# A change to a kernel

A Trainium2 kernel in raw Bass. Each change is traced through the code before it is run; then its result is given, and at the end why.

## The inputs

The reference program's inputs, by name, type and shape:

~~~text
x: float32 [4, 512, 256]
ctx_1024: float32 [4, 64, 256]
L0_attn_lambdas: float32 [6, 1, 1, 256]
L0_attn_k_A: float32 [256, 64]
L0_attn_k_B: float32 [64, 256]
L0_attn_g_A: float32 [256, 128]
L0_attn_g_B: float32 [128, 256]
L0_attn_w_A: float32 [256, 64]
L0_attn_w_B: float32 [64, 256]
L0_attn_w_miu: float32 [1, 1, 256]
L0_attn_a_A: float32 [256, 64]
L0_attn_a_B: float32 [64, 256]
L0_attn_a_time: float32 [1, 1, 256]
L0_attn_x_A: float32 [256, 192]
L0_attn_x_B: float32 [6, 32, 256]
L0_attn_x_miu: float32 [1, 1, 256]
L0_attn_x_time: float32 [4, 64]
L0_attn_gn_gamma: float32 [256]
L0_attn_gn_beta: float32 [256]
L0_attn_rW: float32 [256, 256]
L0_attn_kW: float32 [256, 256]
L0_attn_vW: float32 [256, 256]
L0_attn_oW: float32 [256, 256]
L0_xattn_Wq: float32 [16, 256, 16]
L0_xattn_bq: float32 [16, 16]
L0_xattn_Wk: float32 [16, 256, 16]
L0_xattn_bk: float32 [16, 16]
L0_xattn_Wv: float32 [16, 256, 16]
L0_xattn_bv: float32 [16, 16]
L0_xattn_Wo: float32 [256, 256]
L0_xattn_bo: float32 [256]
L0_ffn_Wg: float32 [256, 8]
L0_ffn_bg: float32 [8]
L0_ffn_W1: float32 [8, 256, 1024]
L0_ffn_W2: float32 [8, 256, 1024]
L0_ffn_W3: float32 [8, 1024, 256]
L1_attn_in_proj_w: float32 [4, 256, 1024]
L1_attn_conv_w: float32 [4, 512, 4]
L1_attn_conv_b: float32 [4, 512]
L1_attn_x_proj_w: float32 [4, 512, 48]
L1_attn_dt_proj_w: float32 [4, 16, 512]
L1_attn_dt_proj_b: float32 [4, 512]
L1_attn_A_log: float32 [4, 512, 16]
L1_attn_D: float32 [4, 512]
L1_attn_out_proj_w: float32 [4, 512, 256]
L1_attn_ln_w: float32 [4, 256]
L1_attn_ln_b: float32 [4, 256]
L1_xattn_fm_w: float32 [16, 16]
L1_xattn_fm_b: float32 [16]
L1_xattn_fc_w: float32 [256, 512]
L1_xattn_fc_b: float32 [256]
L1_ffn_ln1_g: float32 [256]
L1_ffn_ln1_b: float32 [256]
L1_ffn_w1: float32 [1024, 256]
L1_ffn_b1: float32 [1024]
L1_ffn_ln2_g: float32 [1024]
L1_ffn_ln2_b: float32 [1024]
L1_ffn_w2: float32 [256, 1024]
L1_ffn_b2: float32 [256]
~~~

## The kernel

This version passes the check below. Parts that the changes do not touch are left out, as marked.

~~~python
from contextlib import ExitStack
import numpy as np
import concourse.bass as bass
from concourse import mybir
F32 = mybir.dt.float32
BF16 = mybir.dt.bfloat16
U32 = mybir.dt.uint32
I32 = mybir.dt.int32
ALU = mybir.AluOpType
ACT = mybir.ActivationFunctionType
AX = mybir.AxisListType
ds, ts = bass.ds, bass.ts
P = 128
B, T, D = 4, 512, 256
TOK = B * T
NT = TOK // P
TPB = T // P
DC = D // P
LN_EPS = 1e-5
class Steps:
    def __init__(self, sem, names, before=0):
        self.sem, self.names, self.next, self.before = sem, names.split(), 0, before
# ... lines 23 to 27 left out
    def at(self, name, turn=0):
        return self.sem, (turn + self.before) * len(self.names) + self.names.index(name) + 2
# ... lines 30 to 34 left out
    def sb(name, shape, dt=F32):
        return ctx.enter_context(nc.sbuf_tensor(name, shape, dt))
# ... lines 37 to 41 left out
def hold(eng, m, at):
    eng.wait_ge(*at)
    eng.sem_inc(m.passed, 1)
# ... lines 45 to 52 left out
    sb, pb, sem = memory(nc, ctx)
    m = Shared()
    m.x = sb("x", [P, NT, D])
    m.ident = sb("ident", [P, P])
# ... lines 57 to 64 left out
    sb, pb, sem = memory(nc, ctx)
# ... lines 66 to 74 left out
    at = np.arange(width)
    out[:, at, :, at] = vectors.transpose(2, 0, 1)
    return out
def layout(inputs):
# ... lines 79 to 92 left out
    a["xattn_WoT"] = np.ascontiguousarray(a["L0_xattn_Wo"].T.reshape(16, 16, D).transpose(1, 0, 2).reshape(D, D))
    a["feature_map"] = np.ascontiguousarray(np.tile(a["L1_xattn_fm_w"].T, (8, 1)))
    a["feature_bias"] = np.ascontiguousarray(np.tile(a["L1_xattn_fm_b"], 8).reshape(P, 1))
    a["feature_bias_row"] = np.ascontiguousarray(np.tile(a["L1_xattn_fm_b"], 16))
    a["feature_out"] = np.ascontiguousarray(a["L1_xattn_fc_w"].T)
    for n in ("w1", "w2"):
        a[f"ffn_{n}_transposed"] = np.ascontiguousarray(a[f"L1_ffn_{n}"].T)
# ... lines 100 to 104 left out
def shape_constants():
    s, t = np.arange(P)[:, None] % 32, np.arange(32)[None, :]
    masks = []
    for w in (32, 16, 8):
        same = (s // w == t // w) & (s % w < w // 2) & (t % w >= w // 2)
        masks.append(np.stack([same, same], 1))
    same = s // 4 == t // 4
    masks.append(np.stack([same & (s < t), same & (s <= t)], 1))
    level = np.stack(masks, 1)
    level = np.repeat(level[:, :, None], 2, axis=2).reshape(P, 4, P)
    return {
        "carry_bound": np.tile(np.where((np.arange(NT) % TPB == TPB - 1)[:, None], 0.0, [[-3.4e38, 3.4e38]]).astype(np.float32), (P, 1, 1)),
        "up_to": np.triu(np.ones((P, P), np.float32)),
        "first_tile": np.tile((np.arange(NT) != 0).astype(np.float32), (P, 8, 1)),
# ... lines 119 to 125 stand in the diff
LN_VECTOR, LN_SCALAR = "lnstats lnmean lneps lnrstd lnout", "lnsqrt"
class ln_buffers:
    def __init__(self, sb, name, n):
        self.n = n
        self.stats, self.mv = sb(f"{name}_stats", [P, n, 6]), sb(f"{name}_mv", [P, n, 2])
        self.sd, self.rstd = sb(f"{name}_sd", [P, n]), sb(f"{name}_rstd", [P, n])
def ln_vector(nc, v, m, dve, act, turn, ln, src, dst, eps=LN_EPS, pre="ln"):
    ln_statistics(nc, v, m, dve, turn, ln, src, eps, pre)
    ln_normalise(nc, v, dve, act, turn, ln, src, dst, pre)
def ln_statistics(nc, v, m, dve, turn, ln, src, eps=LN_EPS, pre="ln"):
    hold(v, m, dve.done(turn))
    for i in range(ln.n):
        s = nc.vector.bn_stats(ln.stats[:, i, :], src(i))
    s.then_inc(*dve(pre + "stats"))
    hold(v, m, dve.at(pre + "stats", turn))
# ... lines 141 to 145 left out
def ln_normalise(nc, v, dve, act, turn, ln, src, dst, pre="ln"):
# ... lines 147 to 149 left out
    for i in range(ln.n):
        s = nc.vector.tensor_scalar(dst(i), src(i), ln.mv[:, i, 0:1], ln.rstd[:, i:i + 1], ALU.subtract, ALU.mult)
# ... lines 152 to 162 left out
H1, N1 = 4, 64
CH = 32
NCH = P // CH
# ... lines 166 to 168 left out
def rwkv_features(nc, g, m):
    with ExitStack() as ctx:
        sb, pb, sem = memory(nc, ctx)
# ... lines 172 to 196 left out
        bank = [pb(f"rf_p{i}", [P, 512]) for i in range(8)]
        mix_in, mixed_in, rw_in, kv_in, ag_in = (sem(f"rf_{n}_in") for n in ("mix", "mixed", "rw", "kv", "ag"))
        ready = sem("rf_ready")
        signal = lambda name, steps: Steps(sem(f"rf_{name}"), steps, 2)
# ... lines 201 to 219 left out
        with nc.Block() as block:
            @block.sync
            def _(sp):
# ... lines 223 to 225 left out
                def chunks(n):
                    return g[n].rearrange("(c p) n -> p c n", p=P)
                xB = g["L0_attn_x_B"].rearrange("a k n -> (a k) n")
                rows(0)
                sp.dma_start(m.ident[:, :], g["identity"]).then_inc(m.consts_in, 16)
                sp.dma_start(vec[:, :], g["rwkv_columns"]).then_inc(mix_in, 16)
                sp.dma_start(xA[:, :, :], chunks("L0_attn_x_A")).then_inc(mix_in, 16)
                sp.dma_start(xB0[:, :], xB[0:P, :]).then_inc(mixed_in, 16)
                sp.dma_start(xB1[:, :], xB[P:192, :]).then_inc(mixed_in, 16)
                sp.dma_start(wT["rW"][:, :, :], chunks("rW_transposed")).then_inc(rw_in, 16)
                sp.dma_start(lowA["w"][:, :, :], chunks("L0_attn_w_A")).then_inc(rw_in, 16)
                sp.dma_start(lowB["w"][:, :], g["L0_attn_w_B"]).then_inc(rw_in, 16)
                sp.dma_start(lowA["k"][:, :, :], chunks("L0_attn_k_A")).then_inc(kv_in, 16)
                sp.dma_start(wT["kW"][:, :, :], chunks("kW_transposed")).then_inc(kv_in, 16)
                sp.dma_start(lowB["k"][:, :], g["L0_attn_k_B"]).then_inc(kv_in, 16)
                sp.dma_start(wT["vW"][:, :, :], chunks("vW_transposed")).then_inc(kv_in, 16)
                rows(1)
                for n in "ag":
                    sp.dma_start(lowA[n][:, :, :], chunks(f"L0_attn_{n}_A")).then_inc(ag_in, 16)
# ... lines 245 to 250 left out
            def _(v):
# ... lines 252 to 313 left out
                def bonus(b):
                    v.wait_ge(*pe_t.at("bonus", b))
                    tsc(m.bonus[:, TPB * b:TPB * b + TPB, :], bank[3][:, 0:TPB * H1].rearrange("p (t h) -> p t h", t=TPB), -1.0, None, ALU.mult).then_inc(*dve_t("bonus"))
# ... lines 317 to 339 left out
            def _(a):
# ... lines 341 to 365 left out
                for b in range(B):
# ... lines 367 to 387 left out
                    for h in range(2):
                        a.wait_ge(*pe.at(f"pv{h}", b))
                        nc.scalar.activation(m.v[:, TPB * b + 2 * h:TPB * b + 2 * h + 2, :], bank[h][:, :].rearrange("p (t n) -> p t n", t=2), ACT.Copy).then_inc(*act(f"v{h}"))
                    a.wait_ge(*pe.at("pa1", b))
                    nc.scalar.activation(low[0:64, :], bank[2][0:64, :], ACT.Copy).then_inc(*act("la"))
# ... lines 393 to 403 left out
                    for h in range(2):
                        a.wait_ge(*pe.at(f"pg{2 + h}", b))
                        nc.scalar.activation(m.g[:, TPB * b + 2 * h:TPB * b + 2 * h + 2, :], bank[h][:, :].rearrange("p (t n) -> p t n", t=2), ACT.Copy).then_inc(*act(f"g{h}"))
# ... lines 407 to 524 left out
def rwkv_scan(nc, g, m):
    LEVELS = [(32, 15), (16, 7), (8, 3), (4, 1)]
    NL = len(LEVELS)
    W2 = DC * P
    HP = range(DC)
    with ExitStack() as ctx:
        sb, pb, sem = memory(nc, ctx)
        dif = sb("rs_dif", [P, NL + 3, W2])
        Ep, Em = sb("rs_Ep", [P, NL + 2, W2]), sb("rs_Em", [P, NL + 1, W2])
        left = sb("rs_left", [P, NL, 2, W2])
        right = sb("rs_right", [P, NL, 2, W2])
        base = sb("rs_base", [P, 3, W2])
        rt = sb("rs_rt", [P, 2, DC, P])
        Eend = sb("rs_Eend", [P, 2, DC * NCH])
# ... lines 539 to 558 stand in the diff
        each = lambda name: " ".join(f"{name}{h}" for h in heads) + " "
        pe = signal("tensor", "tr " + each("lv") + each("q") + " ".join(f"n{h}{k}" for k in range(5) for h in heads) + " rp mn y1")
# ... lines 561 to 567 stand in the diff
        def flat(arr, it):
            return arr[:, ds(it, 1), :, :].rearrange("p o c n -> p (o c n)")
        def later(ap, l):
            width = LEVELS[l][0]
            ap = ap.rearrange("p k (g w) -> p k g w", w=width)
            return ap[:, :, :, width // 2:] if l < LAST else ap
        def level_out(h, l):
            width, n = LEVELS[l][0], 2 * CH if l < LAST else 4 * CH
            return bank[h][:, l * 2 * CH:l * 2 * CH + n].rearrange("p (k g w) -> p k g w", k=4, g=CH // width)
        def rt_of(it):
            return rt[:, ds(it % 2, 1), :, :].rearrange("p o c n -> p (o c) n")
# ... lines 579 to 604 stand in the diff
                def factors(j):
                    a.wait_ge(*dvf.at("dif", j))
                    nc.scalar.activation(Ep[:, :, :], dif[:, 0:NL + 2, :], ACT.Exp).then_inc(*acf("ep"))
                    nc.scalar.activation(Em[:, :, :], dif[:, 2:NL + 3, :], ACT.Exp, scale=-1.0).then_inc(*acf("em"))
                def state_y(it):
                    a.wait_ge(*pes.at("y", it))
                    y = m.y[:, ds(it, 1), :, :].rearrange("p o c (x i) -> p (o c) x i", x=2)
                    for odd, bk in ((0, bank[7]), (1, bank[4])):
                        i = nc.scalar.activation(y[:, :, odd, :], bk[:, 0:P].rearrange("p (c i) -> p c i", c=DC), ACT.Copy)
                    i.then_inc(*acs("y"))
                def body(it, state=True, following=True):
                    a.wait_ge(*pe.at("tr", it))
                    a.wait_ge(*pool.at(f"xa{H1 - 1}", it - 1))
                    nc.scalar.activation(tm[:, 0:2, :], bank[2][:, :].rearrange("p (x n) -> p x n", x=2), ACT.Copy)
                    nc.scalar.activation(tm[:, 2, :], bank[3][:, 0:W2], ACT.Copy).then_inc(*act("tm"))
                    if state:
# ... lines 621 to 632 stand in the diff
                    for q in range(NCH):
                        i = nc.scalar.activation(NN[:, q, :, :], bank[q][:, 0:W2].rearrange("p (h x i) -> p h x i", h=DC, x=2)[:, :, 1, :], ACT.Copy)
                    i.then_inc(*act("nn"))
                factors(0)
                body(0, state=False)
                with a.Fori(1, NT - 1) as it:
                    body(it)
                body(NT - 1, following=False)
                state_y(NT - 1)
            @block.vector
# ... lines 643 to 649 stand in the diff
                for h in heads:
                    nc.vector.memset(full(Ac[h]), 0.0)
                def decay(j):
                    c = dif[:, 1, :]
                    v.wait_ge(*acf.at("em", j - 1))
                    v.wait_ge(*dvf.turns(j))
                    nc.vector.tensor_tensor_scan(c, reset[:, :], flat(m.w, j), 0.0, ALU.mult, ALU.add).then_inc(*dvf("cum"))
                    v.wait_ge(*dvf.at("cum", j))
                    nc.vector.tensor_tensor(dif[:, 0, :], c, flat(m.w, j), ALU.subtract)
                    for row, (width, ref) in enumerate(LEVELS + [(CH, CH - 1)]):
                        cg = c.rearrange("p (n w) -> p n w", w=width)
                        i = nc.vector.tensor_tensor(dif[:, 2 + row, :].rearrange("p (n w) -> p n w", w=width), cg,
                                                    cg[:, :, ref:ref + 1].broadcast_to([P, W2 // width, width]), ALU.subtract)
                    i.then_inc(*dvf("dif"))
                def wide(arr, j, n=W2):
                    return arr[:, ds(j, 1), :, :].rearrange("p o c n -> p o (c n)")[:, :, W2 - n:].broadcast_to([P, NL, n])
                def left_factors(j):
                    v.wait_ge(*acf.at("em", j))
                    v.wait_ge(*pe.at(f"lv{H1 - 1}", j - 1))
                    stt(left[:, :, 0, 1:], Ep[:, 2:, 0:W2 - 1], MAX_FACTOR, wide(m.a, j, W2 - 1), ALU.min, ALU.mult)
# ... lines 670 to 673 left out
                def base_factors(j):
                    nc.vector.tensor_tensor(base[:, AT, :], Ep[:, 0, :], flat(m.a, j), ALU.mult)
                    nc.vector.tensor_tensor(base[:, BT, :], Em[:, NL, :], flat(m.b, j), ALU.mult)
                    nc.vector.tensor_tensor(base[:, KT, :], Em[:, NL, :], flat(m.kk, j), ALU.mult)
                    v.wait_ge(*dve.at("rp", j - 2))
                    nc.vector.tensor_tensor(rt_of(j).rearrange("p c n -> p (c n)"), Ep[:, 1, :], flat(m.r, j), ALU.mult).then_inc(*dvf("base"))
                    v.wait_ge(*dve.at("mt", j - 2))
                    nc.vector.tensor_copy(Eend[:, ds(j % 2, 1), :].rearrange("p o n -> p (o n)"),
                                          Ep[:, 1, :].rearrange("p (n w) -> p n w", w=CH)[:, :, CH - 1]).then_inc(*dvf("end"))
                def state_step(it, q):
# ... lines 684 to 686 left out
                    for po in (0, N1):
                        i = nc.vector.tensor_tensor(S[po:po + N1, q + 1, :, :], bank[5 + po // N1][po:po + N1, 0:P].rearrange("p (c i) -> p c i", c=DC),
                                                    NN[po:po + N1, q, :, :], ALU.add)
                    i.then_inc(*dvs(f"s{q}"))
                def carry(it):
                    v.wait_ge(*pes.at("y", it))
                    v.wait_ge(*dvs.at(f"s{NCH - 1}", it))
                    at = lambda k: bound[:, ds(it, 1), k:k + 1].rearrange("p o n -> p (o n)")
                    nc.vector.tensor_scalar(S[:, 0, :, :], S[:, NCH, :, :], at(0), at(1), ALU.max, ALU.min).then_inc(*dvs("carry"))
                def body(it, state=True, following=True):
                    for h in heads:
                        if state:
                            state_step(it - 1, h)
# ... lines 700 to 706 stand in the diff
                                                      later(levelmask[:, l, :].rearrange("p (k t) -> p k t", k=4), l), level_out(h, l)).then_inc(*dve(f"ac{h}{l}"))
                    if state:
                        carry(it - 1)
# ... lines 710 to 717 stand in the diff
                    v.wait_ge(*pes.at("y", it - 1))
                    nc.vector.tensor_tensor(RT[:, :, :], bank[4][:, 0:W2].rearrange("p (c n) -> p c n", c=DC), rt_of(it), ALU.add).then_inc(*dve("rp"))
                    if following:
                        left_factors(it + 1)
                        right_factors(it + 1)
                        base_factors(it + 1)
                    v.wait_ge(*pe.at("mn", it))
                    for q in range(NCH):
                        for hp in HP:
                            n = hp * NCH + q
                            i = stt(MT[:, q, hp, :], eye64[:, :], Eend[:, ds(it % 2, 1), n:n + 1].rearrange("p o n -> p (o n)"),
                                    bank[q][:, hp * P:hp * P + N1], ALU.mult, ALU.add)
# ... lines 730 to 735 left out
                with v.Fori(1, NT - 1) as it:
                    body(it)
                body(NT - 1, following=False)
                for q in range(NCH):
                    state_step(NT - 1, q)
                carry(NT - 1)
            @block.tensor
# ... lines 743 to 750 stand in the diff
                def state_step(it, q):
                    hold(t, m, dvs.at(f"s{q - 1}", it) if q else dvs.at("carry", it - 1))
                    for h in heads:
                        hp, po = half[h]
                        i = mm(bank[5 + h % 2][po:po + N1, hp * N1:(hp + 1) * N1], MT[po:po + N1, q, hp, :], S[po:po + N1, q, hp, :], start=True, stop=True)
                    i.then_inc(*pes(f"s{q}"))
                def state_y(it):
                    for h in heads:
                        hp, po = half[h]
                        for q in range(NCH):
                            s = slice(CH * q, CH * q + CH)
                            i = mm(y_out(h)[s, :], RT[po:po + N1, hp, s], S[po:po + N1, q, hp, :], start=False, stop=h >= 2)
                    i.then_inc(*pes("y"))
                def levels(h):
                    hp, po = half[h]
                    for l in range(NL):
                        for bk in range(2):
                            for q in range(NCH):
                                at = hp * P + CH * q
                                i = mm(level_out(h, l)[CH * q:CH * q + CH, 2 * bk:2 * bk + 2], right[po:po + N1, l, bk, at:at + CH],
                                       later(left[po:po + N1, l, :, at:at + CH], l), start=True, stop=True)
                    i.then_inc(*pe(f"lv{h}"))
                def body(it, state=True):
                    hold(t, m, dvf.at("end", it))
                    hold(t, m, dve.at("mt", it - 1))
                    hold(t, m, act.at("nn", it - 1))
                    for x in range(3):
                        for hp in HP:
                            i = nc.tensor.transpose(bank[2 + x // 2][:, (x % 2) * W2 + hp * P:(x % 2) * W2 + hp * P + P], base[:, x, hp * P:(hp + 1) * P], m.ident[:, :])
                    i.then_inc(*pe("tr"))
                    for h in heads:
                        if state:
                            state_step(it - 1, h)
                        if h == 2:
                            hold(t, m, act.at("tm", it))
                        levels(h)
                    if state:
                        state_y(it - 1)
                    t.wait_ge(*pool.at("vs", it))
# ... lines 790 to 814 stand in the diff
                        for h in heads:
                            hp, po = half[h]
                            hc = slice(h * N1, (h + 1) * N1)
                            o = bank[q][po:po + N1, hp * P:(hp + 1) * P]
                            mm(o[:, 0:N1], W[h][s, :], tm[s, BT, hc], start=True, stop=True)
                            mm(o[:, N1:], tm[s, BT, hc], U[h][s, :], start=True, stop=False)
                            i = mm(o[:, N1:], tm[s, KT, hc], vs[s, hc], start=False, stop=True)
                    i.then_inc(*pe("mn"))
                    t.wait_ge(*dve.at("rp", it))
# ... lines 824 to 831 stand in the diff
                    body(it)
                hold(t, m, dve.at("mt", NT - 1))
                for q in range(NCH):
                    state_step(NT - 1, q)
                state_y(NT - 1)
def rwkv_output(nc, g, m):
    with ExitStack() as ctx:
        sb, pb, sem = memory(nc, ctx)
        oWT = sb("ro_oWT", [P, DC, D])
        gamma, beta = sb("ro_gamma", [P, D]), sb("ro_beta", [P, D])
        NG = TPB * H1
# ... lines 843 to 846 left out
        bank = [pb(f"ro_p{i}", [P, 512]) for i in range(4)]
        weights_in = sem("ro_weights_in")
        signal = lambda name, steps: Steps(sem(f"ro_{name}"), steps, 1)
# ... lines 850 to 852 left out
        with nc.Block() as block:
# ... lines 854 to 859 left out
            def _(po):
                begin(po, pool)
                po.wait_ge(weights_in, 48)
                with po.Fori(0, B) as b:
# ... lines 864 to 870 left out
                    nc.gpsimd.tensor_tensor(full(vb), full(vb), beta[:, :].rearrange("p (o n) -> p o n", o=1).broadcast_to([P, TPB, D]), ALU.add).then_inc(*pool("beta"))
            @block.vector
            def _(v):
# ... lines 874 to 876 left out
                def gated(b):
# ... lines 878 to 883 left out
                    tt(full(z), full(z), gamma[:, :].rearrange("p (o n) -> p o n", o=1).broadcast_to([P, TPB, D]), ALU.mult).then_inc(*dve_z("gamma"))
# ... lines 885 to 934 left out
def cross_attention(nc, g, m):
# ... lines 936 to 939 left out
    with ExitStack() as ctx:
        sb, pb, sem = memory(nc, ctx)
        W = {n: sb(f"ca_W{n}", [P, DC, D]) for n in "qkv"}
# ... lines 943 to 960 left out
        bank = [pb(f"ca_p{i}", [P, 512]) for i in range(8)]
        context_in, weights_in = sem("ca_context_in"), sem("ca_weights_in")
        us = range(UN)
        signal = lambda name, steps: Steps(sem(f"ca_{name}"), steps, 1)
# ... lines 965 to 970 left out
        with nc.Block() as block:
            @block.sync
            def _(sp):
# ... lines 974 to 979 left out
                for dst, src in loads:
                    sp.dma_start(dst, src).then_inc(weights_in, 16)
            n_loads = 16 * 8
            @block.gpsimd
            def _(po):
# ... lines 985 to 990 left out
                def body(b, following=True):
                    for u in us:
# ... lines 993 to 995 left out
                        nc.gpsimd.tensor_tensor(A[:, u % NE, :, :], E[:, u % NE, :, :],
                                                sm[:, u % NE, :].rearrange("p (h o) -> p h o", o=1).broadcast_to([P, HC, SK]), ALU.mult).then_inc(*pool_u(f"nm{u}"))
# ... lines 998 to 1004 left out
            def _(a):
                begin(a, act_h, act_u, act_t)
                def copy_x(b):
# ... lines 1008 to 1011 left out
                    nc.scalar.activation(cT[:, :, :], bank[2][:, 0:D].rearrange("p (c n) -> p c n", c=DC), ACT.Copy).then_inc(*act_h("xT"))
# ... lines 1013 to 1020 left out
                def body(b, tail=True, following=True):
                    def at(u):
                        a.wait_ge(*pe_u.at(f"at{u}", b))
                        tl, c = u // DC, u % DC
                        nc.scalar.activation(aT[:, c, :, tl * P:(tl + 1) * P], bank[6 + u % 2][:, :].rearrange("p (j n) -> p j n", j=NPAIR), ACT.Copy).then_inc(*act_u(f"at{u}"))
# ... lines 1026 to 1051 left out
            def _(v):
# ... lines 1053 to 1055 left out
                def head(b):
# ... lines 1057 to 1066 left out
                    tt(full(Vbd), vv[:, :].rearrange("p (j x k) -> p j x k", j=H2 // 2, x=2),
                       m.headsum[:, :].rearrange("p (o x k) -> p o x k", o=1, k=1).broadcast_to([P, H2 // 2, 2, K2]), ALU.mult).then_inc(*dve_h("vbd"))
                def finish(b):
# ... lines 1070 to 1076 left out
                    tt(xv, xv, bo[:, :].rearrange("p (o n) -> p o n", o=1).broadcast_to([P, TPB, D]), ALU.add).then_inc(*dve_t("bo"))
                    x = lambda i: m.x[:, ds(TPB * b + i, 1), :].rearrange("p o n -> p (o n)")
                    ln_vector(nc, v, m, dve_t, act_t, b, ln, x, x)
                def body(b, tail=True):
                    def wide(t, u):
                        return t[:, u % NE, :].rearrange("p (h o) -> p h o", o=1).broadcast_to([P, HC, SK])
                    def sums(u):
                        v.wait_ge(*act_u.at(f"ex{u}", b))
                        nc.vector.tensor_reduce(sm[:, u % NE, :], E[:, u % NE, :, :], AX.X, ALU.add).then_inc(*dve_u(f"sm{u}"))
                        v.wait_ge(*dve_u.at(f"sm{u}", b))
                        nc.vector.reciprocal(sm[:, u % NE, :], sm[:, u % NE, :]).then_inc(*dve_u(f"rc{u}"))
                    for u in us:
                        v.wait_ge(*pe_u.at(f"sc{u}", b))
                        s = bank[4 + u % 2][:, :].rearrange("p (h s) -> p h s", h=HC)
                        nc.vector.tensor_reduce(mx[:, u % NE, :], s, AX.X, ALU.max).then_inc(*dve_u(f"mx{u}"))
# ... lines 1092 to 1107 left out
            def _(t):
# ... lines 1109 to 1118 left out
                def projections(b):
# ... lines 1120 to 1124 left out
                    product(nc, bank[3][:, 0:D], [(cT[:, c, :], W["v"][:, c, :]) for c in range(DC)]).then_inc(*pe_h("qkv"))
                def body(b, following=True):
                    def at(u):
                        t.wait_ge(*pool_u.at(f"nm{u}", b))
                        if u == 0:
                            t.wait_ge(*dve_t.at("res", b - 1))
                        if u >= 2:
                            t.wait_ge(*act_u.at(f"at{u - 2}", b))
                        for j in range(NPAIR):
                            i = nc.tensor.transpose(bank[6 + u % 2][:, j * P:(j + 1) * P], A[:, u % NE, 2 * j:2 * j + 2, :].rearrange("p h s -> p (h s)"), m.ident[:, :])
                        i.then_inc(*pe_u(f"at{u}"))
# ... lines 1136 to 1175 left out
    sb, pb, sem = memory(nc, ctx)
# ... lines 1177 to 1183 left out
def expert_weights(sp, g, m, e, buf):
    for dst, name in ((m.W12[buf][0], "L0_ffn_W1"), (m.W12[buf][1], "L0_ffn_W2"), (m.W3[buf], "L0_ffn_W3")):
        sp.dma_start(full(dst), g[name][ds(e, 1), :, :].rearrange("o (c p) n -> p (o c) n", p=P)).then_inc(m.w_in[buf], 16)
def moe_route(nc, g, m):
    with ExitStack() as ctx:
        sb, pb, sem = memory(nc, ctx)
# ... lines 1190 to 1200 left out
        before, seq = sb("mr_before", [P, E8, NT]), sb("mr_seq", [P, NT, E8])
# ... lines 1202 to 1204 left out
        bank = [pb(f"mr_p{i}", [P, 512]) for i in range(4)]
# ... lines 1206 to 1214 left out
        with nc.Block() as block:
            @block.sync
            def _(sp):
                for dst, src in ((full(Wg), g["L0_ffn_Wg"].rearrange("(c p) n -> p c n", p=P)), (full(bg), g["L0_ffn_bg"].partition_broadcast(P)),
                                 (full(upto), g["up_to"]), (full(first), g["first_tile"]), (full(expert), g["expert_number"])):
                    sp.dma_start(dst, src).then_inc(weights_in, 16)
                sp.wait_ge(m.zeroed, 1)
                sp.dma_start(m.rows_in.rearrange("(t p) n -> p t n", p=P),
                             m.zero[:, :].rearrange("p (o n) -> p o n", o=1).broadcast_to([P, SLOTS // P, D])).then_inc(m.rows_zero, 16)
# ... lines 1224 to 1262 left out
            def _(v):
# ... lines 1264 to 1267 left out
                with v.Fori(0, B) as b:
                    turn_free(v, m, b, act)
                    v.wait_ge(*pe.at("lg", b))
                    tt(logits[:, ds(TPB * b, TPB), :], bank[2][:, 0:TPB * E8].rearrange("p (t e) -> p t e", t=TPB),
                       bg[:, :].rearrange("p (o e) -> p o e", o=1).broadcast_to([P, TPB, E8]), ALU.add).then_inc(*dve("lg"))
# ... lines 1273 to 1305 left out
                nc.vector.tensor_reduce(full(pos), full(pick), AX.X, ALU.add).then_inc(*dve2("pos"))
# ... lines 1307 to 1325 left out
def moe_experts(nc, g, m):
# ... lines 1327 to 1329 left out
    with ExitStack() as ctx:
        sb, pb, sem = memory(nc, ctx)
# ... lines 1332 to 1338 left out
        bank = [pb(f"me_p{i}", [P, 512]) for i in range(8)]
# ... lines 1340 to 1352 left out
        with nc.Block() as block:
# ... lines 1354 to 1379 left out
            def _(a):
# ... lines 1381 to 1389 left out
                for n in ns:
# ... lines 1391 to 1404 left out
                    nc.scalar.activation(buf[0:CT[2][1], 2, :], bank[7][0:CT[2][1], 0:D], ACT.Copy).then_inc(*act("o"))
# ... lines 1406 to 1464 left out
        sb, pb, sem = memory(nc, ctx)
# ... lines 1466 to 1474 left out
SU, CU = DSTATE // SPLIT, 2
NBUF, NBC = 4, 3
def mamba(nc, g, m):
# ... lines 1478 to 1481 left out
    with ExitStack() as ctx:
        sb, pb, sem = memory(nc, ctx)
        scratch = nc.dram_tensor("mamba_BC", [TURNS, 2 * DSTATE, T], F32, kind="Internal").ap()
# ... lines 1485 to 1508 left out
        bank = [pb(f"mb_p{i}", [P, 512]) for i in range(2)]
# ... lines 1510 to 1515 left out
        each = lambda *names: " ".join(f"{n}{c}" for c in ms for n in names)
        per = lambda *names: " ".join(f"{n}{k}{c}" for k in us for c in "ab" for n in names)
        signal = lambda name, steps, before=2: Steps(sem(f"mb_{name}"), steps, before)
# ... lines 1519 to 1537 left out
        def tiles(turn, i=0, n=TPB):
# ... lines 1539 to 1544 left out
        with nc.Block() as block:
            @block.sync
            def _(sp):
# ... lines 1548 to 1560 left out
                def load_bc(k, it):
                    e = k % HALF
                    src = scratch[it:it + 1, :, :].rearrange("o (x n) t -> (o x) n t", x=2)[:, SU * e:SU * (e + 1), :].partition_broadcast(P)
                    sp.dma_start(full(buffer(k, it)), src).then_inc(bc_in[(UN * it + k) % NBC], 16)
# ... lines 1565 to 1567 left out
                for dst, src in ((full(A), g["L1_attn_A_log"].rearrange("l (c p) n -> p (l c) n", p=P)),
                                 (full(colv), g["mamba_columns"])):
                    sp.dma_start(dst, src).then_inc(all_in, 16)
# ... lines 1571 to 1666 left out
            def _(a):
# ... lines 1668 to 1674 left out
                def copy_u(j, c):
# ... lines 1676 to 1678 left out
                    av(upad[:, c, DCONV - 1:], bank[c % 2][:, :], ACT.Copy).then_inc(*acf(f"u{c}"))
# ... lines 1680 to 1689 left out
                def copy_pr(j):
                    a.wait_ge(*ppf.at("pr", j))
                    a.wait_ge(bc_out, 16 * j)
                    av(pr[:, :], bank[0][0:DTR + 2 * DSTATE, :], ACT.Copy).then_inc(*acf("pr"))
# ... lines 1694 to 1715 left out
                def inputs(it, half):
                    kb, tb = before(half * HALF, it, 1)
                    a.wait_ge(*pof.at("du", it))
                    for c, part in enumerate("ab"):
                        a.wait_ge(*dvs.at(f"bx{kb}{part}", tb))
                        av(du[c][:, :], poly[:, half * CU + c, :], ACT.Copy).then_inc(*acd(f"du{half}{part}"))
# ... lines 1722 to 1899 left out
            def _(t):
                mm = nc.tensor.matmul
# ... lines 1902 to 1933 left out
                def rate(j, cs):
                    for c in cs:
                        t.wait_ge(*acf.at(f"d{c - 2}" if c >= 2 else "pr", j))
                        mm(bank[1 - c % 2][:, :], dt_w[:, c * P:(c + 1) * P], pr[0:DTR, :], start=True, stop=True).then_inc(*ppf(f"d{c}"))
# ... lines 1938 to 1993 left out
def feature_attention(nc, g, m):
# ... lines 1995 to 1999 left out
    with ExitStack() as ctx:
        sb, pb, sem = memory(nc, ctx)
# ... lines 2002 to 2019 left out
        bank = [pb(f"fa_p{i}", [P, 512]) for i in range(8)]
        context_in, weights_in, negated, mapped = sem("fa_context_in"), sem("fa_weights_in"), sem("fa_negated"), sem("fa_mapped")
        us = range(UN)
        signal = lambda name, steps: Steps(sem(f"fa_{name}"), steps, 2)
# ... lines 2024 to 2029 left out
        with nc.Block() as block:
            @block.sync
            def _(sp):
# ... lines 2033 to 2037 left out
                for dst, src in loads:
                    sp.dma_start(dst, src).then_inc(weights_in, 16)
# ... lines 2040 to 2042 left out
            def _(po):
                begin(po, pool_u)
                for b in range(B):
                    for u in us:
# ... lines 2047 to 2049 left out
                        nc.gpsimd.tensor_tensor(A[:, u % NE, :, :], E[:, u % NE, :, :],
                                                sm[:, u % NE, :].rearrange("p (h o) -> p h o", o=1).broadcast_to([P, HC, SK]), ALU.mult).then_inc(*pool_u(f"nm{u}"))
            @block.scalar
            def _(a):
                av = nc.scalar.activation
                begin(a, act_h, act_u, act_t, m.ws_a)
                def copy_x(j):
# ... lines 2057 to 2060 left out
                    av(cT[:, :, :], bank[2][:, 0:D].rearrange("p (c n) -> p c n", c=DC), ACT.Copy).then_inc(*act_h("xT"))
# ... lines 2062 to 2085 left out
                for b in range(B):
                    more = b + 1 < B
                    def at(u):
                        if u == 0:
                            a.wait_ge(*pe_t.at("o", b - 2))
                        a.wait_ge(*pe_u.at(f"at{u}", b))
                        tl, c = u // DC, u % DC
                        av(aT[:, b % 2, c, :, tl * P:(tl + 1) * P], bank[6 + u % 2][:, :].rearrange("p (j n) -> p j n", j=NPAIR), ACT.Copy).then_inc(*act_u(f"at{u}"))
# ... lines 2094 to 2114 left out
            def _(v):
# ... lines 2116 to 2119 left out
                tt(full(F), fm[:, :].rearrange("p (o e) -> p o e", o=1).broadcast_to([P, HC, K2]),
                   hmask[:, :].rearrange("p (h o) -> p h o", o=1).broadcast_to([P, HC, K2]), ALU.mult).then_inc(mapped, 1)
# ... lines 2122 to 2146 left out
                def finish(b):
                    v.wait_ge(*dve_t.at("res", b))
                    xv = m.x[:, TPB * b:TPB * b + TPB, :]
                    tt(xv, xv, fcb[:, :].rearrange("p (o n) -> p o n", o=1).broadcast_to([P, TPB, D]), ALU.add).then_inc(*dve_t("fcb"))
# ... lines 2151 to 2156 left out
                for b in range(B):
# ... lines 2158 to 2160 left out
                    def sums(u):
                        v.wait_ge(*act_u.at(f"ex{u}", b))
                        nc.vector.tensor_reduce(sm[:, u % NE, :], E[:, u % NE, :, :], AX.X, ALU.add).then_inc(*dve_u(f"sm{u}"))
                        v.wait_ge(*dve_u.at(f"sm{u}", b))
                        nc.vector.reciprocal(sm[:, u % NE, :], sm[:, u % NE, :]).then_inc(*dve_u(f"rc{u}"))
                    for u in us:
                        v.wait_ge(*pe_u.at(f"sc{u}", b))
                        s = bank[4 + u % 2][:, :].rearrange("p (h s) -> p h s", h=HC)
                        nc.vector.tensor_reduce(mx[:, u % NE, :], s, AX.X, ALU.max).then_inc(*dve_u(f"mx{u}"))
# ... lines 2170 to 2242 left out
                    def at(u):
                        t.wait_ge(*pool_u.at(f"nm{u}", b))
                        t.wait_ge(*(act_u.at(f"at{u - 2}", b) if u >= 2 else act_u.at(f"at{UN - 2 + u}", b - 1)))
                        for j in range(NPAIR):
                            i = nc.tensor.transpose(bank[6 + u % 2][:, j * P:(j + 1) * P], flat(A[:, u % NE, 2 * j:2 * j + 2, :]), m.ident[:, :])
                        i.then_inc(*pe_u(f"at{u}"))
# ... lines 2249 to 2276 left out
    sb, pb, sem = memory(nc, ctx)
# ... lines 2278 to 2284 left out
def weight_loads(sp, g, m):
    for dst, name in ((m.w1, "ffn_w1_transposed"), (m.w2, "ffn_w2_transposed")):
        sp.dma_start(full(dst), g[name].rearrange("(c p) n -> p c n", p=P)).then_inc(m.w_in, 16)
# ... lines 2288 to 2316 left out
def quantised_ffn(nc, g, m):
    with ExitStack() as ctx:
        sb, pb, sem = memory(nc, ctx)
# ... lines 2320 to 2331 left out
        bank = [pb(f"qf_p{i}", [P, 512]) for i in range(4)]
# ... lines 2333 to 2336 left out
        each = lambda *names: " ".join(f"{n}{q}" for q in tl for n in names)
        groups = lambda *names: " ".join(f"{n}{q}" for n in names for q in tl)
        signal = lambda name, steps: Steps(sem(f"qf_{name}"), steps, 2)
# ... lines 2340 to 2348 left out
        row = lambda n, w: rows[n][:, :].rearrange("p (o n) -> p o n", o=1).broadcast_to([P, TPB, w])
# ... lines 2350 to 2353 left out
        with nc.Block() as block:
            @block.sync
            def _(sp):
                def vectors(landed, names):
                    for n, src in names:
                        sp.dma_start(full(rows[n]), g[f"L1_ffn_{src}"].partition_broadcast(P)).then_inc(landed, 16)
# ... lines 2360 to 2366 left out
            def _(a):
# ... lines 2368 to 2372 left out
                def first_half(j):
# ... lines 2374 to 2378 left out
                    av(h1T[:, :, :].rearrange("p c t -> p (c t)"), tbank[0][:, :], ACT.Copy).then_inc(*act1("h1T"))
# ... lines 2380 to 2395 left out
                def copies(b):
                    for q in tl:
                        a.wait_ge(*pe2.at(f"h2T{q}", b))
                        a.wait_ge(*pe2.at(f"o{q}", b - 1))
                        av(h2T[:, q, :, :].rearrange("p c t -> p (c t)"), tbank[q % 2][:, :], ACT.Copy).then_inc(*acth(f"h2T{q}"))
# ... lines 2401 to 2423 left out
            def _(v):
# ... lines 2425 to 2437 left out
                def affine(dve, j, src, h, mean, inverse, gain, offset):
                    v.wait_ge(*dve.at("rstd", j))
                    for q in tl:
                        stt(h(q), src(q), mean[:, q, 0:1], gain, ALU.subtract, ALU.mult).then_inc(*dve(f"g{q}"))
# ... lines 2442 to 2444 left out
                def largest(dve, j, h, sc):
                    v.wait_ge(*dve.at(f"n{TPB - 1}", j))
                    nc.vector.tensor_reduce(sc["max"][:, :], h, AX.X, ALU.max, apply_absolute_value=True).then_inc(*dve("max"))
# ... lines 2448 to 2531 left out
                nc.vector.tensor_copy(identb[:, :], m.ident[:, :]).then_inc(ident_made, 1)
# ... lines 2533 to 2625 left out
~~~

## The check

Each version is built for the chip and then run in the instruction-level simulator with its race detector on. The run must end, and the outputs must be finite and agree with the reference within bounds. A version can fail by a data race, a semaphore race, a deadlock, NaN or inf, wrong values, a read of memory that it has not written, or a refusal by the build. The simulator fills memory that was never written with NaN and refuses most reads of bytes that still belong to an earlier tile.

## Change 1, to the kernel above

~~~diff
--- before.py
+++ after.py
@@ -119,7 +119,6 @@
         "expert_number": np.tile(np.arange(8, dtype=np.float32), (P, NT, 1)),
         "head_mask": (np.arange(P)[:, None] // 16 == np.arange(8)[None]).astype(np.float32),
         "level_masks": np.ascontiguousarray(level.astype(np.uint32)),
-        "block_mask": np.repeat((np.arange(P)[:, None] // 32 == np.arange(4)[None]).astype(np.float32)[:, :, None], 32, 2),
         "chunk_reset": np.tile((np.arange(256) % 32 != 0).astype(np.float32), (P, 1)),
         "eye_twice": np.tile(np.eye(64, dtype=np.float32), (2, 1)),
     }
@@ -539,20 +538,19 @@
         tm = sb("rs_tm", [P, 3, W2])
         vs = sb("rs_vs", [P, W2])
         Ac = [sb(f"rs_Ac{h}", [P, 2, 2, CH]) for h in range(H1)]
-        Abd = [sb(f"rs_Abd{h}", [P, 4, P]) for h in range(H1)]
-        PQX = [sb(f"rs_PQX{h}", [P, 3 * P]) for h in range(H1)]
+        PQ = [sb(f"rs_PQ{h}", [P, 2, CH]) for h in range(H1)]
+        X = [sb(f"rs_X{h}", [P, 2, N1]) for h in range(H1)]
         RT = sb("rs_RT", [P, DC, P])
         MT, NN = sb("rs_MT", [P, NCH, DC, N1]), sb("rs_NN", [P, NCH, DC, N1])
         S = sb("rs_S", [P, NCH + 1, DC, N1])
         levelmask = sb("rs_levelmask", [P, NL, 4 * CH], U32)
-        blockmask = sb("rs_blockmask", [P, NCH, CH])
         reset = sb("rs_reset", [P, W2])
         zeros = sb("rs_zeros", [P, P])
         bound = sb("rs_bound", [P, NT, 2])
         eye64 = sb("rs_eye64", [P, N1])
         bank = [pb(f"rs_p{i}", [P, 512]) for i in range(8)]
         AT, BT, KT = range(3)
-        BA, BR, KA, KR = range(4)
+        BA, BR, KA, KR = ((x, y) for x in range(2) for y in range(2))
         heads = range(H1)
         LAST = NL - 1
         signal = lambda name, steps: Steps(sem(f"rs_{name}"), steps, 1)
@@ -561,7 +559,7 @@
         dve = signal("vector", " ".join(f"ac{h}{l}" for h in heads for l in range(NL)) + " "
                      + " ".join(f"x{h}{k}" for k in range(5) for h in heads) + " rp mt")
         act = signal("scalar", "tm " + each("q") + " ".join(f"n{h}{k}" for k in range(4) for h in heads) + " nn")
-        pool = signal("pool", "vs " + each("xa") + each("bd"))
+        pool = signal("pool", "vs " + each("xa"))
         dvf, acf = signal("vector_f", "cum dif left right base end"), signal("scalar_f", "ep em")
         pes, dvs, acs = signal("tensor_s", "s0 s1 s2 s3 y"), signal("vector_s", "s0 s1 s2 s3 carry"), signal("scalar_s", "y")
         masks_in = sem("rs_masks_in")
@@ -579,26 +577,19 @@
         with nc.Block() as block:
             @block.sync
             def _(sp):
-                for dst, src in ((levelmask, g["level_masks"]), (blockmask, g["block_mask"]), (reset, g["chunk_reset"]),
+                for dst, src in ((levelmask, g["level_masks"]), (reset, g["chunk_reset"]),
                                  (eye64, g["eye_twice"]), (bound, g["carry_bound"])):
                     sp.dma_start(full(dst), src).then_inc(masks_in, 16)
             @block.gpsimd
             def _(po):
                 begin(po, pool)
-                po.wait_ge(masks_in, 80)
+                po.wait_ge(masks_in, 64)
                 with po.Fori(0, NT) as it:
                     hold(po, m, pe.at("y1", it - 1))
                     nc.gpsimd.tensor_copy(vs[:, :], m.v[:, ds(it, 1), :].rearrange("p o n -> p (o n)")).then_inc(*pool("vs"))
                     hold(po, m, act.at("tm", it))
                     for h in heads:
-                        nc.gpsimd.tensor_copy(PQX[h][:, 2 * P:2 * P + N1], tm[:, AT, h * N1:(h + 1) * N1]).then_inc(*pool(f"xa{h}"))
-                    for h in heads:
-                        po.wait_ge(*dve.at(f"ac{h}{LAST}", it))
-                        nc.gpsimd.tensor_tensor(
-                            Abd[h][:, :, :].rearrange("p m (q t) -> p m q t", q=NCH),
-                            Ac[h][:, :, :, :].rearrange("p x y (o t) -> p (x y) o t", o=1).broadcast_to([P, 4, NCH, CH]),
-                            blockmask[:, :, :].rearrange("p (o q) t -> p o q t", o=1).broadcast_to([P, 4, NCH, CH]),
-                            ALU.mult).then_inc(*pool(f"bd{h}"))
+                        nc.gpsimd.tensor_copy(X[h][:, 0, :], tm[:, AT, h * N1:(h + 1) * N1]).then_inc(*pool(f"xa{h}"))
             @block.scalar
             def _(a):
                 begin(a, act, acf, acs)
@@ -621,12 +612,13 @@
                         state_y(it - 1)
                     for h in heads:
                         a.wait_ge(*pe.at(f"q{h}", it))
-                        nc.scalar.activation(PQX[h][:, P:2 * P], bank[h][:, P:2 * P], ACT.Copy)
-                        nc.scalar.activation(PQX[h][:, 2 * P + N1:], bank[4 + h][:, N1:P], ACT.Copy).then_inc(*act(f"q{h}"))
+                        nc.scalar.activation(PQ[h][:, 1, :], bank[h][:, CH:2 * CH], ACT.Copy)
+                        nc.scalar.activation(X[h][:, 1, :], bank[4 + h][:, N1:P], ACT.Copy).then_inc(*act(f"q{h}"))
                     for k in range(4):
                         for h in heads:
+                            n = 2 if k < 3 else 1
                             a.wait_ge(*pe.at(f"n{h}{k}", it))
-                            nc.scalar.activation(PQX[h][:, 0:2 * P], bank[h][:, 0:2 * P], ACT.Copy).then_inc(*act(f"n{h}{k}"))
+                            nc.scalar.activation(PQ[h][:, 0:n, :], bank[h][:, 0:n * CH].rearrange("p (x t) -> p x t", x=n), ACT.Copy).then_inc(*act(f"n{h}{k}"))
                         if following and k == 1:
                             factors(it + 1)
                     a.wait_ge(*dve.at("mt", it))
@@ -643,7 +635,7 @@
             def _(v):
                 begin(v, dve, dvf, dvs)
                 stt = nc.vector.scalar_tensor_tensor
-                v.wait_ge(masks_in, 80)
+                v.wait_ge(masks_in, 64)
                 nc.vector.memset(left[:, :, 0, 0:1], 0.0)
                 nc.vector.memset(S[:, 0, :, :], 0.0)
                 nc.vector.memset(zeros[:, :], 0.0)
@@ -700,7 +692,6 @@
                         for l in range(NL):
                             if l == 0:
                                 hold(v, m, pe.at(f"lv{h}", it))
-                                hold(v, m, pool.at(f"bd{h}", it - 1))
                             else:
                                 hold(v, m, dve.at(f"ac{h}{l - 1}", it))
                             nc.vector.copy_predicated(later(Ac[h][:, :, :, :].rearrange("p x y t -> p (x y) t"), l),
@@ -710,8 +701,7 @@
                     for k in range(5):
                         for h in heads:
                             v.wait_ge(*pe.at(f"n{h}{k}", it))
-                            X = PQX[h][:, 2 * P:3 * P]
-                            nc.vector.tensor_tensor(X, bank[4 + h][:, 0:P], X, ALU.add).then_inc(*dve(f"x{h}{k}"))
+                            nc.vector.tensor_tensor(X[h][:, :, :], bank[4 + h][:, 0:P].rearrange("p (x i) -> p x i", x=2), X[h][:, :, :], ALU.add).then_inc(*dve(f"x{h}{k}"))
                         if following and k == 0:
                             decay(it + 1)
                     v.wait_ge(*pe.at("rp", it))
@@ -743,8 +733,11 @@
             def _(t):
                 mm = nc.tensor.matmul
                 begin(t, pe, pes)
-                W = [PQX[h][:, 2 * P:2 * P + N1] for h in heads]
-                U = [PQX[h][:, 2 * P + N1:3 * P] for h in heads]
+                W = [X[h][:, 0, :] for h in heads]
+                U = [X[h][:, 1, :] for h in heads]
+                quads = [slice(CH * q, CH * q + CH) for q in range(NCH)]
+                def chunks(h, kind):
+                    return Ac[h][:, kind[0], kind[1], :]
                 half = [(h // 2, N1 * (h % 2)) for h in heads]
                 def y_out(h):
                     return (bank[4] if h % 2 else bank[7])[:, half[h][0] * N1:(half[h][0] + 1) * N1]
@@ -790,25 +783,36 @@
                     hold(t, m, acs.at("y", it - 1))
                     hold(t, m, dvs.at(f"s{NCH - 1}", it - 1))
                     for h in heads:
-                        t.wait_ge(*pool.at(f"bd{h}", it))
-                        nc.tensor.transpose(bank[h][:, P:2 * P], Abd[h][:, BA, :], m.ident[:, :])
-                        mm(bank[4 + h][:, N1:P], Abd[h][:, KA, :], vs[:, h * N1:(h + 1) * N1], start=True, stop=True).then_inc(*pe(f"q{h}"))
+                        hold(t, m, dve.at(f"ac{h}{LAST}", it))
+                        for s in quads:
+                            mm(bank[h][s, CH:2 * CH], chunks(h, BA)[s, :], m.ident[s, s], start=True, stop=True)
+                        for s in quads:
+                            i = mm(bank[4 + h][s, N1:P], chunks(h, KA)[s, :], vs[s, h * N1:(h + 1) * N1], start=True, stop=True)
+                        i.then_inc(*pe(f"q{h}"))
                     for k in range(5):
                         for h in heads:
                             if k == 0:
-                                t.wait_ge(*act.at(f"q{h}", it))
+                                hold(t, m, act.at(f"q{h}", it))
+                                if h == 0:
+                                    hold(t, m, pool.at(f"xa{H1 - 1}", it))
                             else:
-                                t.wait_ge(*act.at(f"n{h}{k - 1}", it))
-                                t.wait_ge(*dve.at(f"x{h}{k - 1}", it))
-                            Pk = PQX[h][:, 0:P] if k else Abd[h][:, BA, :]
+                                hold(t, m, act.at(f"n{h}{k - 1}", it))
+                                hold(t, m, dve.at(f"x{h}{k - 1}", it))
+                            Pk, Qk = (PQ[h][:, 0, :] if k else chunks(h, BA)), PQ[h][:, 1, :]
+                            if k < 3:
+                                for s in quads:
+                                    mm(bank[h][s, CH:2 * CH], Pk[s, :], Qk[s, :], start=True, stop=True)
                             if k < 4:
-                                mm(bank[h][:, P:2 * P], Pk, PQX[h][:, P:2 * P], start=True, stop=True)
-                                mm(bank[h][:, 0:P], PQX[h][:, P:2 * P], Pk, start=True, stop=True)
-                            mm(bank[4 + h][:, 0:P], Pk, PQX[h][:, 2 * P:3 * P], start=True, stop=True).then_inc(*pe(f"n{h}{k}"))
+                                for s in quads:
+                                    mm(bank[h][s, 0:CH], Qk[s, :], Pk[s, :], start=True, stop=True)
+                            for s in quads:
+                                i = mm(bank[4 + h][s, 0:P], Pk[s, :], X[h][s, :, :].rearrange("p x i -> p (x i)"), start=True, stop=True)
+                            i.then_inc(*pe(f"n{h}{k}"))
                     t.wait_ge(*dve.at(f"x{H1 - 1}4", it))
                     for h in heads:
                         hp, po = half[h]
-                        i = mm(bank[4][po:po + N1, hp * P:(hp + 1) * P], W[h], Abd[h][:, BR, :], start=True, stop=True)
+                        for q, s in enumerate(quads):
+                            i = mm(bank[4][po:po + N1, hp * P + CH * q:hp * P + CH * q + CH], W[h][s, :], chunks(h, BR)[s, :], start=True, stop=True)
                     i.then_inc(*pe("rp"))
                     for q in range(NCH):
                         s = slice(CH * q, CH * q + CH)
@@ -824,8 +828,10 @@
                     for yb in (bank[7], bank[4]):
                         mm(yb[:, 0:P], zeros[:, :], m.ident[:, :], start=True, stop=False)
                     for h in heads:
-                        mm(y_out(h), Abd[h][:, BR, :], U[h], start=False, stop=False)
-                        i = mm(y_out(h), Abd[h][:, KR, :], vs[:, h * N1:(h + 1) * N1], start=False, stop=False)
+                        for s in quads:
+                            mm(y_out(h)[s, :], chunks(h, BR)[s, :], U[h][s, :], start=False, stop=False)
+                        for s in quads:
+                            i = mm(y_out(h)[s, :], chunks(h, KR)[s, :], vs[s, h * N1:(h + 1) * N1], start=False, stop=False)
                     i.then_inc(*pe("y1"))
                 body(0, state=False)
                 with t.Fori(1, NT) as it:
~~~

### Trace

1. The hunks, in order.
 - Constants: `block_mask` goes.
 - Buffers: `Abd` and `PQX` go. `PQ` [P,2,32] and `X` [P,2,64] per head arrive, `blockmask` goes, and `BA, BR, KA, KR` become index pairs into `Ac`.
 - Signals: `bd{h}` leaves `pool`.
 - sync and gpsimd: four mask loads, the wait becomes 64, `xa` writes `X[h][:, 0, :]`, and the block-diagonal product goes.
 - scalar: copies go from `bank[h]` and `bank[4 + h]` into `PQ` and `X`, with one plane at k = 3.
 - vector: the wait becomes 64, the `bd` hold goes, and the `x{h}{k}` add uses `X`.
 - tensor: `W`, `U`, `quads` and `chunks` are defined. The `q`, `n`, `rp` and `y1` products split into four 32-row matmuls each, on banks 0-7.

2. Do the loads and names agree? There are four loads of 16, which make 64, and both waits say 64. The pairs come out as BA=(0,0), BR=(0,1), KA=(1,0), KR=(1,1). These match the old flattened `(x y)` order 0..3. No printed line still reads `Abd`, `PQX` or `blockmask`.

3. Is the arithmetic the same? Old `Abd` held `Ac[p, m, t]` at column 32q+t only where p//32 = q. Its product therefore gave, for quadrant q, the sum over p in that quadrant.
 - `mm(bank[h][s, CH:2 * CH], chunks(h, BA)[s, :], m.ident[s, s]...)` gives the 32x32 transpose of each block, as before.
 - In the doubling loop, k=0 takes P from `Ac` and Q from `PQ[h][:, 1, :]`. k=0,1,2 produce Q and P, k=3 produces P alone from the Q of k=2, and k=4 needs only P.
 - The scalar copy uses n=2 for k<3 and n=1 at k=3, so every copied column was just written in all four quadrants. Neither NaN nor wrong values arise here.

4. Who writes `X` before the first add? Plane 0 comes from the pool's `xa{h}`, plane 1 from the scalar copy that signals `q{h}`. DVE reads both after `pe.at(f"n{h}{k}", it)`. Before n00, PE holds on `act.at("q0")` and `pool.at("xa3")`. One pool counter covers xa0..xa3, and later heads also hold on their own `q{h}`. The removed DVE-to-pool wait is thus replaced through PE.

5. Write after read on `X`. In turn it-1, PE reads W in `mn` and U in `y1`. The pool holds `pe.at("y1", it - 1)` before writing plane 0. The scalar engine writes plane 1 after `q{h}` of turn it, which PE completes after y1 of it-1; the Trainium skill's TensorE page says matmuls complete in program order. That order closes it for turns 0 up to NT-1 = 15.

6. `Ac` is now read by PE directly. RAW: `hold(t, m, dve.at(f"ac{h}{LAST}", it))` precedes the `q` matmuls. WAR: the next `copy_predicated` at l=0 holds `pe.at(f"lv{h}", it)`, issued after `y1` of it-1. The pool no longer reads `Ac`, so the lost `bd` hold protected nothing that remains.

7. Does `q` overwrite level outputs that are still needed? `level_out` uses columns 0:320 of `bank[h]`, and `q{h}` writes 32:64 there. The `ac{h}3` hold comes after all four DVE reads of that bank, because each level holds on the one before. Banks 4 and 7 are free by `hold(t, m, acs.at("y", it - 1))`.

8. Can the waits form a cycle? Pool xa waits on `tm`; `tm` waits on `tr` and on xa of it-1; `q` waits on `ac`, `ac` on `lv`, and n waits on q. The order is acyclic, and one wait chain shorter than before.

9. Operand legality. Each piece has K=32 at row start 0, 32, 64 or 96, and M=32 at the same output start, or M=64 at 0 or 64. The unchanged `mn` already uses K=32 rows with M=64 outputs, and the row and column starts are at 0/32/64/96 as the TensorE page asks. N is at most 128. Nothing is refused here.

10. Do the small matmuls share a PSUM bank while running side by side? A K=32 matmul on rows 32q occupies row tile q only. Old `rp` used `W[h]` over all 128 rows. New `rp` issues, for h=0 (po=0, hp=0):
 - q=0: rows 0-31 into `bank[4][0:64, 0:32]`
 - q=1: rows 32-63 into `bank[4][0:64, 32:64]`
 - q=2: rows 64-95 into `bank[4][0:64, 64:96]`
 - q=3: rows 96-127 into `bank[4][0:64, 96:128]`

 All four write bank 4 in quadrants 0 and 1 from four row tiles. h=1 does the same in quadrants 2 and 3; h=2 and h=3 repeat it at columns 128:256. There is no wait inside `for q, s in enumerate(quads)`; only the last carries `pe("rp")`.

11. Does queue order close that? The PSUM page of the Trainium skill says different row tiles cannot access one bank at the same time and that software must synchronise them. It reports two TensorE writes from different row tiles of one mode into one bank and quadrant raising `PSUM_COLLISION`, at four or more fp32 columns. Here each writes 32 columns. Ordered completion does not separate overlapping streams. Disjoint columns do not help either, since the unit is bank and quadrant.

12. How do the unchanged products avoid it? `mn` sends row tile q to `bank[q]`. `state_y` sends rows 0-63 to bank 7 and rows 64-127 to bank 4. `state_step` splits the same way over `bank[5 + h % 2]`. Each row tile has its own bank; the new `rp` has no such separation.

13. The other new products. `q`, `n` and `y1` put row tile q into quadrant q of one bank, so their quadrants differ. Under the strict per-bank statement they conflict too; the measured collision is for a shared quadrant, so they are weaker suspects.

14. `y1` accumulation: `zeros` with start=True sets the bits of columns 0:128 in banks 7 and 4, then every piece has start=False in its own quadrant. The sums hold.

15. Ranking. The values, handoffs and waits close. The remaining fault is the four row tiles of `rp` writing bank 4 with nothing between them, in every turn from the first; the `q` and `n` forms might be reported earlier if whole banks are compared. The forecast is a PSUM bank conflict, with doubt over whether the detector compares two TensorE writes.

Verdict before the run: it fails with a data race (chance of passing: 30 in 100).

### Result

The version failed with a data race.

~~~text
PsumBankConflict: PSUM bank conflict (core 0): PE WRITE(rs_p4) and the earlier PE WRITE(rs_p4) both use PSUM bank 4, partitions 0-31, and nothing orders them: the earlier instruction is PE instruction #631 and engine PE is only synchronized with PE instructions through #630. PSUM collision: two Tensor Engine matmuls from different row tiles (stationary operands at SBUF partitions 0 and 32, tiling mode 32x64) write the same PSUM bank quadrant (partitions 0-63 and 0-63) without ordering. The PE array runs different row tiles of one tiling mode concurrently; on trn2 this is NRT error 1004 (PSUM_COLLISION) at 4 or more fp32 columns per matmul and silently wrong sums at 1-2 columns.
Prior Instruction I-2383 :  PE Matmult wait:S[rs_vector]>=75 out=[dt.float32@rs_p4_set:[[512, 64], [1, 32]]] in=[dt.float32@rs_Ac0_set+32:[[128, 32], [1, 32]], dt.float32@rs_X0_set:[[128, 32], [1, 64]]] start_tensor_calc=True stop_tensor_calc=True tile_size=(32, 64) tile_position=(0, 0) 
Current Instruction I-2384 :  PE Matmult out=[dt.float32@rs_p4_set+32:[[512, 64], [1, 32]]] in=[dt.float32@rs_Ac0_set+4128:[[128, 32], [1, 32]], dt.float32@rs_X0_set+4096:[[128, 32], [1, 64]]] start_tensor_calc=True stop_tensor_calc=True tile_size=(32, 64) tile_position=(32, 0) 
~~~

## Trying a fix

Step 10 found this fault. I-2383 and I-2384 are its first two `rp` pieces, row tiles 0 and 32 of mode 32x64, both writing `rs_p4` partitions 0-63. A repair must order successive row tiles; own-semaphore waits keep bank 4 and its reader unchanged.

~~~diff
--- before.py
+++ after.py
@@ -556,5 +556,5 @@
         signal = lambda name, steps: Steps(sem(f"rs_{name}"), steps, 1)
         each = lambda name: " ".join(f"{name}{h}" for h in heads) + " "
-        pe = signal("tensor", "tr " + each("lv") + each("q") + " ".join(f"n{h}{k}" for k in range(5) for h in heads) + " rp mn y1")
+        pe = signal("tensor", "tr " + each("lv") + each("q") + " ".join(f"n{h}{k}" for k in range(5) for h in heads) + " rp0 rp1 rp2 rp mn y1")
         dve = signal("vector", " ".join(f"ac{h}{l}" for h in heads for l in range(NL)) + " "
                      + " ".join(f"x{h}{k}" for k in range(5) for h in heads) + " rp mt")
@@ -810,9 +810,11 @@
                             i.then_inc(*pe(f"n{h}{k}"))
                     t.wait_ge(*dve.at(f"x{H1 - 1}4", it))
-                    for h in heads:
-                        hp, po = half[h]
-                        for q, s in enumerate(quads):
+                    for q, s in enumerate(quads):
+                        if q:
+                            t.wait_ge(*pe.at(f"rp{q - 1}", it))
+                        for h in heads:
+                            hp, po = half[h]
                             i = mm(bank[4][po:po + N1, hp * P + CH * q:hp * P + CH * q + CH], W[h][s, :], chunks(h, BR)[s, :], start=True, stop=True)
-                    i.then_inc(*pe("rp"))
+                        i.then_inc(*pe(f"rp{q}" if q < NCH - 1 else "rp"))
                     for q in range(NCH):
                         s = slice(CH * q, CH * q + CH)
~~~

Each group of four heads uses one row tile, and the next group waits for its last matmul, so no two row tiles overlap in bank 4. The three new steps are issued in name order and every other count follows from `names`. In `q`, `n` and `y1` each quadrant keeps one row tile. The remaining risk is a second fault hidden behind this one, such as in `y1`, or a left-out line that counts steps. Chance of passing: 85 in 100.

The patched version passed the check.

The run confirms that ordering the `rp` row tiles clears the report and that the three added steps keep the counts consistent; it was not run on a chip. The patch cures the fault: each `rp0` to `rp2` wait separates one row tile from the next in bank 4. It gives up the overlap of the four row tiles in `rp`. The split into 32-row pieces stays. Ordering is one repair and not the only one, although the try says that a repair must order the row tiles: a bank of its own for each row tile, as `mn` has, would also keep them apart.

## Why change 1 failed

The deciding rule is in the Trainium skill's PSUM page: different row tiles must not write one bank quadrant together, and disjoint columns do not help. Before the change, `W[h]` and `Abd[h][:, BR, :]` covered all 128 rows, so each head's product was one full-height matmul and had no second row tile to meet. A chip would be harmed by the failing version: the page measured error 1004 at 4 or more fp32 columns, and each piece writes 32.

The trace in hindsight. The forecast was right. Step 10 decided it, and step 11 supplied the rule.

Step 4 is false in "The removed DVE-to-pool wait is thus replaced through PE". The removed vector line, `hold(v, m, pool.at(f"bd{h}", it - 1))`, guarded `Ac`, as step 6 says. What ordered the `xa` copies was the PE wait on `pool.at(f"bd{h}", it)`, and the new `xa` hold replaces that.

The result settles step 15's doubt: the detector does compare two TensorE writes. Step 13's suspects, `q`, `n` and `y1`, stand unchanged in the patched version. The simulator accepted their separate quadrants; on a chip they are not run.

To carry over. When a full-height matmul is split into 32-row pieces, list each piece's row tile, output bank and partition quadrants: pieces of one tiling mode from different row tiles that share a bank quadrant with nothing ordering them collide, even at disjoint columns.
